# A change to a kernel

A Trainium2 kernel in Tile for eight cores. Each change is traced through the code before it is run; then its result is given, and at the end why.

## The inputs

From the reference program:

~~~python
kernel_name = 'mk_adj_resnorm_d4_adj_r2_82d9f9'
~~~

The reference program's inputs, by name, type and shape, before any split over the cores:

~~~text
x: bfloat16 [4096, 64]
adj: bfloat16 [4096, 4096]
L0_gnn_weight: bfloat16 [64, 64]
L0_gnn_bias: bfloat16 [64]
L1_gnn_W1: bfloat16 [64, 64]
L1_gnn_wih1: bfloat16 [192, 64]
L1_gnn_whh1: bfloat16 [192, 64]
L1_gnn_bih1: bfloat16 [192]
L1_gnn_bhh1: bfloat16 [192]
L1_gnn_W2: bfloat16 [64, 64]
L1_gnn_wih2: bfloat16 [192, 64]
L1_gnn_whh2: bfloat16 [192, 64]
L1_gnn_bih2: bfloat16 [192]
L1_gnn_bhh2: bfloat16 [192]
L2_gnn_W: bfloat16 [64, 64]
L3_gnn_W: bfloat16 [64, 128]
~~~

## The kernel

This version passes the check below. Lines that stand in the diff are not repeated here, as marked.

~~~python
# ... lines 1 to 3 stand in the diff
from concourse import mybir
DT = mybir.dt
# ... lines 6 to 14 stand in the diff
def input_shard_spec():
    return {"adj": (("core_a", "core_b", "hbm"), None)}
def kernel(tc, ins, outs):
    nc = tc.nc
# ... lines 19 to 383 stand in the diff
~~~

## The check

Each version is built for the chip and then run in the instruction-level simulator with its race detector on. The run must end, and the outputs must be finite and agree with the reference within bounds. A version can fail by a data race, a semaphore race, a deadlock, NaN or inf, wrong values, a read of memory that it has not written, or a refusal by the build. The simulator fills memory that was never written with NaN and refuses most reads of bytes that still belong to an earlier tile. Tile gives a tile its slot at its first write; tiles of one tag take their slots in the order in which the code first writes them, while other ready work may be reordered; a deadlock over slots is found when the kernel is built.

## Change 1, to the kernel above

~~~diff
--- before.py
+++ after.py
@@ -1,3 +1,4 @@
+import ml_dtypes
 import numpy as np
 import concourse.bass as bass
 import concourse.tile as tile
@@ -6,9 +7,7 @@
 ALU = mybir.AluOpType
 AF = mybir.ActivationFunctionType
 AX = mybir.AxisListType
-N = 4096
-D = 64
-R = 8
+ET = mybir.EngineType
 NB = 8
 CUT = 100.0
 EPS = 1e-5
@@ -19,365 +18,463 @@
     bf, f32, i16 = DT.bfloat16, DT.float32, DT.int16
     x, adj = ins["x"], ins["adj"]
     out = outs[0]
+    pe = nc.tensor
     eye = np.eye(128, dtype=np.float32)
     tri = np.zeros((128, 128), dtype=np.float32)
     for p in range(128):
         tri[p, :p] = -128.0
     cen = np.kron(np.eye(2), np.eye(64) - 1.0 / 64.0).astype(np.float32)
-    consts_np = np.concatenate([eye, tri, np.full((128, 128), -128.0, np.float32), cen, -128.0 * eye], axis=1)
+    consts_np = np.concatenate(
+        [eye, tri, np.full((128, 128), -128.0, np.float32), -128.0 * eye, cen], axis=1
+    ).astype(ml_dtypes.bfloat16)
     consts_d = nc.inline_tensor(consts_np, name="consts_np")
-    with tc.sbuf_pool(name="big", bufs=1) as big, tc.sbuf_pool(name="work", bufs=2) as work:
+    with (
+        tc.sbuf_pool(name="big", bufs=1) as big,
+        tc.sbuf_pool(name="l0", bufs=3) as l0,
+        tc.sbuf_pool(name="lw", bufs=2) as lw,
+        tc.psum_pool(name="ps", bufs=1) as psp,
+    ):
+        banks = [psp.tile([128, 512], f32, name=f"bank{i}") for i in range(8)]
         consts = big.tile([128, 640], bf, name="consts")
-        nc.gpsimd.dma_start(out=consts[:], in_=consts_d[:])
+        nc.scalar.dma_start(out=consts[:], in_=consts_d[:])
         ident = consts[:, 0:128]
         triw = consts[:, 128:256]
         onesw = consts[:, 256:384]
-        cenw = consts[:, 384:512]
-        m128 = consts[:, 512:640]
+        m128 = consts[:, 384:512]
+        cenw = consts[:, 512:640]
         xall = big.tile([128, NB, 256], bf, name="xall")
         adjr = [big.tile([128, 4, 512], bf, name=f"adjr{a}") for a in range(NB)]
         adjv = adj[:, :].rearrange("(p q) c -> p q c", q=4)
+        sync_order = tc.manual_schedule(engines={ET.SP})
+        sync_order.__enter__()
         for a in reversed(range(NB)):
             nc.sync.dma_start(out=adjr[a][:], in_=adjv[:, :, 512 * a : 512 * a + 512])
-        nc.scalar.dma_start(out=xall[:], in_=x[:, :].rearrange("(a p t) f -> p a (t f)", a=NB, p=128))
+            if a == NB - 2:
+                nc.sync.dma_start(out=xall[:], in_=x[:, :].rearrange("(a p t) f -> p a (t f)", a=NB, p=128))
         xown = big.tile([128, 4, 64], bf, name="xown")
         pid = nc.gpsimd.partition_id()
         nc.gpsimd.dma_start(
             out=xown[:], in_=x[bass.ds(pid * 512, 512), :].rearrange("(p t) f -> p t f", t=4)
         )
-        ones_row = big.tile([2, 256], bf, name="ones_row")
-        nc.vector.memset(ones_row[:], 1.0)
+        zt = big.tile([128, 512], bf, name="zt")
+        nc.vector.memset(zt[:], 0.0)
         ones64 = big.tile([128, 64], bf, name="ones64")
         nc.vector.memset(ones64[:], 1.0)
+        ones2 = big.tile([2, 128], bf, name="ones2")
+        nc.vector.memset(ones2[:], 1.0)
         epst = big.tile([128, 1], f32, name="epst")
         nc.vector.memset(epst[:], EPS)
-        gath = [big.tile([128, NB, 256], bf, name=f"gath{k}") for k in range(5)]
+        gath = [[big.tile([128, NB, 128], bf, name=f"gath{k}{c}") for c in range(2)] for k in range(5)]
         adjT = [big.tile([128, 4, 512], bf, name=f"adjT{a}") for a in range(NB)]
-        def bd_tile(name):
-            t = big.tile([128, 128], bf, name=name)
+        def bd_load(name, n, src):
+            t = big.tile([128, n, 128], bf, name=name)
             nc.gpsimd.memset(t[:], 0.0)
-            return t
-        def bd_fill(t, src, bias=None):
             for h in range(2):
                 s = slice(64 * h, 64 * h + 64)
-                if bias is None:
-                    nc.vector.tensor_copy(t[s, s], src[s, :])
+                nc.sync.dma_start(out=t[s, :, s], in_=src)
+            return t
+        one = lambda w: w[:, :].unsqueeze(1)
+        w0 = bd_load("w0", 1, one(ins["L0_gnn_weight"]))
+        b0 = big.tile([128, 1], bf, name="b0")
+        for h in range(2):
+            nc.sync.dma_start(
+                out=b0[64 * h : 64 * h + 64, :], in_=ins["L0_gnn_bias"][:].rearrange("(f o) -> f o", o=1)
+            )
+        gru_in = []
+        for k in (1, 2):
+            wd = bd_load(f"W{k}", 1, one(ins[f"L1_gnn_W{k}"]))
+            wih = bd_load(f"wih{k}", 3, ins[f"L1_gnn_wih{k}"][:, :].rearrange("(g o) f -> o g f", g=3))
+            whh = bd_load(f"whh{k}", 3, ins[f"L1_gnn_whh{k}"][:, :].rearrange("(g o) f -> o g f", g=3))
+            bt = big.tile([2, 4, 2, 64], bf, name=f"bt{k}")
+            nc.gpsimd.memset(bt[:], 0.0)
+            bi = ins[f"L1_gnn_bih{k}"][:].rearrange("(o g f) -> o g f", o=1, g=3)
+            bh = ins[f"L1_gnn_bhh{k}"][:].rearrange("(o g f) -> o g f", o=1, g=3)
+            for h in range(2):
+                nc.sync.dma_start(out=bt[0:1, 0:3, h, :], in_=bi)
+                nc.sync.dma_start(out=bt[1:2, 0:2, h, :], in_=bh[:, 0:2, :])
+                nc.sync.dma_start(out=bt[1:2, 3, h, :], in_=bh[:, 2, :])
+            gru_in.append((wd, wih, whh, bt))
+        w2 = bd_load("w2", 1, one(ins["L2_gnn_W"]))
+        w3 = bd_load("w3", 2, ins["L3_gnn_W"][:, :].rearrange("o (s f) -> o s f", s=2))
+        sync_order.__exit__(None, None, None)
+        def bview(i, n):
+            return banks[i][:].bitcast(bf)[:, 0:n]
+        def mm(o, lhsT, rhs, start, stop):
+            pe.matmul(o, lhsT=lhsT, rhs=rhs, start=start, stop=stop, skip_group_check=True)
+        w02T = big.tile([128, 256], bf, name="w02T")
+        w02c = big.tile([128, 256], bf, name="w02c")
+        w0c, w2c = w02c[:, 0:128], w02c[:, 128:256]
+        w3c = big.tile([128, 2, 128], bf, name="w3c")
+        gru = []
+        prep = []
+        def prep_a():
+            ps = bview(6, 256)
+            pe.transpose(ps[:, 0:128], w0[:, 0, :], ident)
+            pe.transpose(ps[:, 128:256], w2[:, 0, :], ident)
+            nc.vector.tensor_copy(w02T[:], ps)
+        def prep_b():
+            ps = banks[7][:, 0:256]
+            mm(ps[:, 0:128], w02T[:, 0:128], cenw, True, True)
+            mm(ps[:, 128:256], w02T[:, 128:256], cenw, True, True)
+            nc.vector.tensor_copy(w02c[:], ps)
+        def prep_c():
+            ps = banks[6][:, 0:256]
+            mm(ps[:, 0:128], w3[:, 0, :], cenw, True, True)
+            mm(ps[:, 128:256], w3[:, 1, :], cenw, True, True)
+            nc.vector.tensor_tensor(w3c[:, 0, :], ps[:, 0:128], cenw, op=ALU.add)
+            nc.vector.tensor_copy(w3c[:, 1, :], ps[:, 128:256])
+        prep += [prep_a, prep_b, prep_c]
+        for k in range(2):
+            wd, wih, whh, bt = gru_in[k]
+            wihT = big.tile([128, 384], bf, name=f"wihT{k}")
+            wh = big.tile([128, 3, 128], bf, name=f"wh{k}")
+            WT = big.tile([128, 128], bf, name=f"WT{k}")
+            wi = big.tile([128, 3, 128], bf, name=f"wi{k}")
+            gru.append((wi, wh, bt))
+            def p1(wih=wih, wihT=wihT):
+                ps = bview(7, 384)
+                for g in range(3):
+                    pe.transpose(ps[:, 128 * g : 128 * g + 128], wih[:, g, :], ident)
+                nc.vector.tensor_copy(wihT[:], ps)
+            def p2(whh=whh, wh=wh):
+                ps = bview(6, 384)
+                for g in range(3):
+                    pe.transpose(ps[:, 128 * g : 128 * g + 128], whh[:, g, :], ident)
+                nc.scalar.copy(wh[:].rearrange("p g o -> p (g o)"), ps)
+            def p3(wd=wd, WT=WT):
+                ps = bview(7, 128)
+                pe.transpose(ps, wd[:, 0, :], ident)
+                nc.vector.tensor_copy(WT[:], ps)
+            def p4(WT=WT, wihT=wihT, wi=wi):
+                ps = banks[6][:, 0:384]
+                mm(ps, WT[:], wihT[:], True, True)
+                nc.scalar.copy(wi[:].rearrange("p g o -> p (g o)"), ps)
+            prep += [p1, p2, p3, p4]
+        vl0 = l0.tile([128, 512], bf, name="vl")
+        nc.gpsimd.memset(vl0[:], 0.0)
+        nc.gpsimd.memset(vl0[0:1, :], -CUT)
+        vl = {0: vl0}
+        M, S2, V, W, G = {}, {}, {}, {}, {}
+        agg0 = banks[5][:, 0:256]
+        def tr(k, t):
+            a = NB - 1 - k
+            i = (2 * k + t // 2) % 3
+            if t == 0:
+                M[k] = l0.tile([128, 4, 512], bf, name="m")
+                S2[k] = l0.tile([128, 2, 512], bf, name="s2")
+                V[k] = l0.tile([128, 512], bf, name="v")
+                W[k] = l0.tile([128, 4, 512], i16, name="w")
+            pt = bview(i, 1024).rearrange("p (t n) -> p t n", t=2)
+            for q in range(4):
+                o = 256 * (q % 2) + 128 * (q // 2)
+                pe.transpose(pt[:, t % 2, o : o + 128], adjr[a][:, q, t::4], ident)
+            if t % 2 == 1:
+                dst = adjT[a][:, t - 1 : t + 1, :]
+                if t == 3 and (k == 0 or k % 4 == 3):
+                    nc.vector.tensor_copy(dst, pt)
                 else:
-                    nc.vector.tensor_scalar(t[s, s], src[s, :], bias[s, :], None, op0=ALU.add)
-        def center_fill(t, src):
-            ssum = work.tile([128, 1], f32, name="ssum")
-            nc.vector.reduce_sum(ssum[:], src, axis=AX.X)
-            nmean = work.tile([128, 1], f32, name="nmean")
-            nc.vector.tensor_scalar(nmean[:], ssum[:], -1.0 / 64.0, None, op0=ALU.mult)
-            bd_fill(t, src, nmean)
-        wq = nc.gpsimd
-        with tc.psum_pool(name="wps", bufs=1) as wps:
-            w0 = big.tile([128, 64], bf, name="w0")
+                    nc.scalar.copy(dst, pt)
+        def mask(k, tp):
+            a = NB - 1 - k
+            m = M[k]
+            nc.vector.tensor_scalar(
+                m[:, 2 * tp : 2 * tp + 2, :], adjT[a][:, 2 * tp : 2 * tp + 2, :], 0.0, None, op0=ALU.not_equal
+            )
+            nc.vector.tensor_tensor(S2[k][:, tp, :], m[:, 2 * tp, :], m[:, 2 * tp + 1, :], op=ALU.add)
+            if tp == 1:
+                eng = nc.vector if k == 0 else nc.gpsimd
+                eng.tensor_tensor(V[k][:], S2[k][:, 0, :], S2[k][:, 1, :], op=ALU.add)
+                if k < NB - 1:
+                    vl[k + 1] = l0.tile([128, 512], bf, name="vl")
+                    nc.gpsimd.tensor_tensor(vl[k + 1][:], vl[k][:], V[k][:], op=ALU.add)
+        def chain(k, s):
+            t = 3 - s
+            ch = banks[3 + k % 2][:]
+            if s == 0:
+                mm(ch, onesw, vl[k][:], True, False)
+                mm(ch, triw, V[k][:], False, True)
+            else:
+                mm(ch, m128, M[k][:, t + 1, :], False, True)
+            if t != 0:
+                G[k, t] = l0.tile([128, 512], i16, name="g")
+                nc.scalar.activation(G[k, t][:], ch, AF.Relu)
+            else:
+                nc.vector.scalar_tensor_tensor(W[k][:, t, :], ch, 0.0, M[k][:, t, :], op0=ALU.max, op1=ALU.mult)
+        def gate(k, s):
+            t = 3 - s
+            if t != 0:
+                nc.vector.tensor_tensor(
+                    W[k][:, t, :].bitcast(bf), G[k, t][:].bitcast(bf), M[k][:, t, :], op=ALU.mult
+                )
+        def agg(k, s):
+            t, a = 3 - s, NB - 1 - k
             for h in range(2):
-                wq.dma_start(out=w0[64 * h : 64 * h + 64, :], in_=ins["L0_gnn_weight"][:, :])
-            w0c = bd_tile("w0c")
-            center_fill(w0c, w0[:])
-            b0 = big.tile([1, 2, 64], bf, name="b0")
-            for h in range(2):
-                wq.dma_start(out=b0[:, h, :], in_=ins["L0_gnn_bias"][:].unsqueeze(0))
-            b0s = work.tile([1, 1], f32, name="b0s")
-            nc.vector.reduce_sum(b0s[:], b0[:, 0, :], axis=AX.X)
-            b0m = work.tile([1, 1], f32, name="b0m")
-            nc.vector.tensor_scalar(b0m[:], b0s[:], -1.0 / 64.0, None, op0=ALU.mult)
-            b0c = big.tile([1, 128], bf, name="b0c")
-            nc.vector.tensor_scalar(b0c[:], b0[:].rearrange("o h f -> o (h f)"), b0m[:], None, op0=ALU.add)
-            gru = []
-            for k in (1, 2):
-                Wd = big.tile([128, 64], bf, name=f"Wd{k}")
+                mm(
+                    agg0[64 * h : 64 * h + 64, :], xall[:, a, 64 * t : 64 * t + 64],
+                    W[k][:, t, 256 * h : 256 * h + 256].bitcast(bf),
+                    k == 0 and s == 0, k == NB - 1 and s == 3,
+                )
+        order = {ET.PE, ET.Activation, ET.DVE}
+        with tc.manual_schedule(engines=order):
+            for _ in range(5):
+                mm(banks[7][:], zt[:, 0:128], zt[:], True, True)
+            for t in range(4):
+                tr(0, t)
+            mask(0, 0)
+            mask(0, 1)
+            for t in range(4):
+                tr(1, t)
+            steps = {}
+            for k in range(NB):
+                for s in range(4):
+                    steps[4 * k + (k % 2) + 2 * s] = (k, s)
+            for u in range(39):
+                if u - 2 in steps:
+                    agg(*steps[u - 2])
+                if u in steps:
+                    chain(*steps[u])
+                if u - 1 in steps:
+                    gate(*steps[u - 1])
+                kk, t = u // 4 + 2, u % 4
+                if kk < NB:
+                    tr(kk, t)
+                if t == 0 and kk - 1 < NB:
+                    mask(kk - 1, 1)
+                if t == 3 and kk < NB:
+                    mask(kk, 0)
+                if u >= 26 and prep:
+                    prep.pop(0)()
+            while prep:
+                prep.pop(0)()
+        PN, TF, GT, AG = (4, 6), (4, 6), (2, 3), (0, 1)
+        DPS = 7
+        cs = [slice(0, 128), slice(128, 256)]
+        with (
+            tc.collective(
+                replica_groups=[list(range(8))], shared_outs=[g[:] for gg in gath for g in gg], sems=10
+            ) as cc,
+            tc.manual_schedule(engines={ET.PE}),
+        ):
+            pairs = [(a, t) for a in range(NB) for t in range(4)]
+            left = list(pairs)
+            def fill(n):
+                for _ in range(n):
+                    if left:
+                        a, t = left.pop(0)
+                        for h in range(2):
+                            mm(
+                                banks[DPS][64 * h : 64 * h + 64, 0:256], ones64[:],
+                                adjT[a][:, t, 256 * h : 256 * h + 256], (a, t) == (0, 0), not left,
+                            )
+                    else:
+                        mm(banks[5][:, 0:256], zt[:, 0:128], zt[:, 0:256], True, True)
+            def pn(c):
+                return banks[PN[c]][:, 0:128]
+            def tf(c, i=0):
+                return banks[TF[c]][:].bitcast(bf)[:, 512 + 128 * i : 640 + 128 * i]
+            def gt(c, i):
+                return banks[GT[c]][:, 128 * i : 128 * i + 128]
+            def ag(c):
+                return banks[AG[c]][:, 0:128]
+            def to_feat(node, c, dst, i=0, eng=None):
+                pe.transpose(tf(c, i), node, ident)
+                nc.scalar.copy(dst, tf(c, i))
+            def layer_norm(c, outs_):
+                ss = lw.tile([128, 2], f32, name=f"ss{c}")
                 for h in range(2):
-                    wq.dma_start(out=Wd[64 * h : 64 * h + 64, :], in_=ins[f"L1_gnn_W{k}"][:, :])
-                wT = {}
-                for nm in ("wih", "whh"):
-                    wd = big.tile([64, 3, 2, 64], bf, name=f"{nm}d{k}")
-                    for h in range(2):
-                        wq.dma_start(
-                            out=wd[:, :, h, :],
-                            in_=ins[f"L1_gnn_{nm}{k}"][:, :].rearrange("(g o) f -> o g f", g=3),
-                        )
-                    ps = wps.tile([128, 3, 64], bf, name="wtp")
-                    for g in range(3):
-                        nc.tensor.transpose(
-                            ps[:, g, :], wd[:, g, :, :].rearrange("o h f -> o (h f)"), ident[0:64, 0:64]
-                        )
-                    sb = big.tile([128, 3, 64], bf, name=f"{nm}T{k}")
-                    nc.vector.tensor_copy(sb[:], ps[:])
-                    wT[nm] = sb
-                psw = wps.tile([64, 128], bf, name="wwp")
-                nc.tensor.transpose(psw[:], Wd[:], ident)
-                WT = big.tile([64, 128], bf, name=f"WT{k}")
-                nc.vector.tensor_copy(WT[:], psw[:])
-                psc = wps.tile([128, 192], f32, name="wcp")
-                nc.tensor.matmul(
-                    psc[:], lhsT=WT[:], rhs=wT["wih"][0:64, :, :].rearrange("k g o -> k (g o)"), start=True, stop=True
-                )
-                wi, wh = [], []
-                for g in range(3):
-                    t = bd_tile(f"wi{k}{g}")
-                    bd_fill(t, psc[:, 64 * g : 64 * g + 64])
-                    wi.append(t)
-                    t = bd_tile(f"wh{k}{g}")
-                    bd_fill(t, wT["whh"][:, g, :])
-                    wh.append(t)
-                brz = big.tile([2, 2, 2, 64], bf, name=f"brz{k}")
-                bin_ = big.tile([1, 2, 64], bf, name=f"bin{k}")
-                bhn = big.tile([1, 2, 64], bf, name=f"bhn{k}")
-                bi, bh = ins[f"L1_gnn_bih{k}"], ins[f"L1_gnn_bhh{k}"]
-                for h in range(2):
-                    wq.dma_start(out=brz[0:1, :, h, :], in_=bi[0:128].rearrange("(o g f) -> o g f", o=1, g=2))
-                    wq.dma_start(out=brz[1:2, :, h, :], in_=bh[0:128].rearrange("(o g f) -> o g f", o=1, g=2))
-                    wq.dma_start(out=bin_[:, h, :], in_=bi[128:192].unsqueeze(0))
-                    wq.dma_start(out=bhn[:, h, :], in_=bh[128:192].unsqueeze(0))
-                gru.append((wi, wh, brz, bin_, bhn))
-            w2 = big.tile([128, 64], bf, name="w2")
-            for h in range(2):
-                wq.dma_start(out=w2[64 * h : 64 * h + 64, :], in_=ins["L2_gnn_W"][:, :])
-            w2c = bd_tile("w2c")
-            center_fill(w2c, w2[:])
-            w3 = big.tile([64, 2, 2, 64], bf, name="w3")
-            for h in range(2):
-                wq.dma_start(out=w3[:, :, h, :], in_=ins["L3_gnn_W"][:, :].rearrange("o (s f) -> o s f", s=2))
-            w3c = []
-            for s in range(2):
-                ps = wps.tile([128, 64], bf, name="w3p")
-                nc.tensor.transpose(ps[:], w3[:, s, :, :].rearrange("o h f -> o (h f)"), ident[0:64, 0:64])
-                t = bd_tile(f"w3c{s}")
-                center_fill(t, ps[:])
-                w3c.append(t)
-        with (
-            tc.psum_pool(name="ptp", bufs=2) as ptp,
-            tc.psum_pool(name="pch", bufs=3) as pch,
-            tc.psum_pool(name="pag", bufs=1) as pag,
-            tc.sbuf_pool(name="l0", bufs=3) as l0,
-        ):
-            vl = l0.tile([128, 512], bf, name="vl")
-            nc.vector.memset(vl[:], 0.0)
-            nc.vector.memset(vl[0:1, :], -CUT)
-            agg0 = pag.tile([128, 256], f32, name="agg0")
-            for a in reversed(range(NB)):
-                for tp in range(2):
-                    pt = ptp.tile([128, 2, 512], bf, name="pt")
-                    for t in range(2):
-                        for q in range(4):
-                            nc.tensor.transpose(
-                                pt[:, t, 256 * (q % 2) + 128 * (q // 2) : 256 * (q % 2) + 128 * (q // 2) + 128], adjr[a][:, q, 2 * tp + t :: 4], ident
-                            )
-                    if tp == 0:
-                        nc.scalar.copy(adjT[a][:, 0:2, :], pt[:])
-                    else:
-                        nc.vector.tensor_copy(adjT[a][:, 2:4, :], pt[:])
-                m = l0.tile([128, 4, 512], bf, name="m")
-                nc.vector.tensor_scalar(m[:], adjT[a][:], 0.0, None, op0=ALU.not_equal)
-                s2 = l0.tile([128, 2, 512], bf, name="s2")
-                nc.vector.tensor_tensor(s2[:], m[:, 0:2, :], m[:, 2:4, :], op=ALU.add)
-                v = l0.tile([128, 512], bf, name="v")
-                nc.vector.tensor_tensor(v[:], s2[:, 0, :], s2[:, 1, :], op=ALU.add)
-                ch = pch.tile([128, 512], f32, name="ch")
-                nc.tensor.matmul(ch[:], lhsT=triw, rhs=v[:], start=True, stop=False, skip_group_check=True)
-                nc.tensor.matmul(ch[:], lhsT=onesw, rhs=vl[:], start=False, stop=True, skip_group_check=True)
-                if a > 0:
-                    vl2 = l0.tile([128, 512], bf, name="vl")
-                    nc.vector.tensor_tensor(vl2[:], vl[:], v[:], op=ALU.add)
-                    vl = vl2
-                w = l0.tile([128, 4, 512], i16, name="w")
-                for t in reversed(range(4)):
-                    if t < 3:
-                        nc.tensor.matmul(
-                            ch[:], lhsT=m128, rhs=m[:, t + 1, :], start=False, stop=True, skip_group_check=True
-                        )
-                    if t % 2 == 1:
-                        g = l0.tile([128, 512], i16, name="g")
-                        nc.scalar.activation(g[:], ch[:], AF.Relu)
-                        nc.vector.tensor_tensor(
-                            w[:, t, :].bitcast(bf), g[:].bitcast(bf), m[:, t, :], op=ALU.mult
-                        )
-                    else:
-                        nc.vector.scalar_tensor_tensor(
-                            w[:, t, :], ch[:], 0.0, m[:, t, :], op0=ALU.max, op1=ALU.mult
-                        )
-                    for h in range(2):
-                        nc.tensor.matmul(
-                            agg0[64 * h : 64 * h + 64, :],
-                            lhsT=xall[:, a, 64 * t : 64 * t + 64],
-                            rhs=w[:, t, 256 * h : 256 * h + 256].bitcast(bf),
-                            start=(a == NB - 1 and t == 3),
-                            stop=(a == 0 and t == 0),
-                            skip_group_check=True,
-                        )
-            agg0s = big.tile([128, 256], bf, name="agg0s")
-            nc.scalar.mul(agg0s[:], agg0[:], float(2.0 ** (127 - CUT)))
-        def permT(t):
-            return t.rearrange("p (c h) f -> p c h f", c=2)
-        with (
-            tc.psum_pool(name="pb", bufs=1) as pb,
-            tc.sbuf_pool(name="lw", bufs=2) as lw,
-            tc.collective(replica_groups=[list(range(8))], shared_outs=[g[:] for g in gath], sems=5) as cc,
-        ):
-            def to_feat(node, name):
-                ps = pb.tile([128, 2, 128], bf, name="tf")
-                for c in range(2):
-                    nc.tensor.transpose(ps[:, c, :], node[:, 2 * c : 2 * c + 2, :].rearrange("p h f -> p (h f)"), ident)
-                sb = big.tile([128, 256], bf, name=name)
-                nc.vector.tensor_copy(sb[:], ps[:].rearrange("k c p -> k (c p)"))
-                return sb
-            def node_mm(ps, terms, rank1=None):
-                for c in range(2):
-                    n = len(terms) + (rank1 is not None)
-                    for i, (ft, wt) in enumerate(terms):
-                        nc.tensor.matmul(
-                            ps[:, c, :], lhsT=ft[:, 128 * c : 128 * c + 128], rhs=wt,
-                            start=(i == 0), stop=(i == n - 1), skip_group_check=True,
-                        )
-                    if rank1 is not None:
-                        nc.tensor.matmul(
-                            ps[:, c, :], lhsT=ones_row[0:1, 0:128], rhs=rank1, start=False, stop=True,
-                            skip_group_check=True,
-                        )
-            def layer_norm(ps, name, extra=None):
-                sq = lw.tile([128, 256], bf, name="sq")
-                nc.scalar.activation(sq[:], ps[:].rearrange("p c k -> p (c k)"), AF.Square)
-                ss = lw.tile([128, 4], f32, name="ss")
-                nc.vector.reduce_sum(ss[:], sq[:].rearrange("p (g f) -> p g f", f=64), axis=AX.X)
-                sd = lw.tile([128, 4], f32, name="sd")
+                    sq = lw.tile([128, 64], bf, name=f"sq{c}{h}")
+                    v = pn(c)[:, 64 * h : 64 * h + 64]
+                    nc.vector.scalar_tensor_tensor(
+                        sq[:], v, 1.0, v, op0=ALU.mult, op1=ALU.mult, accum_out=ss[:, h : h + 1]
+                    )
+                sd = lw.tile([128, 2], f32, name=f"sd{c}")
                 nc.scalar.activation(sd[:], ss[:], AF.Sqrt, bias=epst[:], scale=1.0 / 64.0)
-                rs = lw.tile([128, 4], f32, name="rs")
+                rs = lw.tile([128, 2], f32, name=f"rs{c}")
                 nc.vector.reciprocal(rs[:], sd[:])
-                res = []
-                psv = ps[:].rearrange("p c (h f) -> p c h f", h=2)
-                for nm, ex in ((name, None),) + (((name + "s", extra),) if extra is not None else ()):
+                pv = pn(c).rearrange("p (h f) -> p h f", h=2)
+                for o, ex in outs_:
                     sc = rs
                     if ex is not None:
-                        sc = lw.tile([128, 4], f32, name="rse")
+                        sc = lw.tile([128, 2], f32, name=f"rse{c}")
                         nc.vector.tensor_tensor(sc[:], rs[:], ex, op=ALU.mult)
-                    o = big.tile([128, 4, 64], bf, name=nm)
-                    scb = sc[:].rearrange("p (c h) -> p c h", c=2).unsqueeze(3).to_broadcast([128, 2, 2, 64])
-                    nc.vector.tensor_tensor(permT(o[:]), psv, scb, op=ALU.mult)
-                    res.append(o)
-                return res
-            def exchange(k, payload):
+                    nc.vector.tensor_tensor(
+                        o.rearrange("p (h f) -> p h f", h=2), pv,
+                        sc[:].unsqueeze(2).to_broadcast([128, 2, 64]), op=ALU.mult,
+                    )
+            def send(k, c, payload):
                 cc.remote_dma_broadcast_einops(
-                    gath[k][:], payload[:].rearrange("p t f -> p (t f)"), remote_sem=cc.sems[k],
-                    repeat="R p f -> S p R f",
+                    gath[k][c][:], payload, remote_sem=cc.sems[2 * k + c], repeat="R p f -> S p R f"
                 )
-                cc.wait_inc(cc.sems[k], 16, acquire=[gath[k][:]])
-            def spmm(lhs, name="agg", post=None):
-                ps = pb.tile([128, 256], f32, name="agg")
+            def recv(k):
+                for c in range(2):
+                    cc.wait_inc(cc.sems[2 * k + c], 16, acquire=[gath[k][c][:]])
+            def spmm(k, p, c, start, stop):
                 for a in range(NB):
-                    for t in range(4):
+                    for t in range(2):
                         for h in range(2):
-                            nc.tensor.matmul(
-                                ps[64 * h : 64 * h + 64, :], lhsT=lhs(a, t),
-                                rhs=adjT[a][:, t, 256 * h : 256 * h + 256],
-                                start=(a == 0 and t == 0),
-                                stop=(a == NB - 1 and t == 3 and post is None),
-                                skip_group_check=True,
+                            mm(
+                                ag(c)[64 * h : 64 * h + 64, :], gath[k][p][:, a, 64 * t : 64 * t + 64],
+                                adjT[a][:, 2 * p + t, 256 * h + 128 * c : 256 * h + 128 * c + 128],
+                                start and (a, t) == (0, 0), stop and (a, t) == (NB - 1, 1),
                             )
-                if post is not None:
-                    nc.tensor.matmul(ps[:], lhsT=ident, rhs=post, start=False, stop=True, skip_group_check=True)
-                return ps
-            xoT = to_feat(xown, "xoT")
-            pn = pb.tile([128, 2, 128], f32, name="pn")
-            node_mm(pn, [(xoT, cenw), (agg0s, w0c[:])], rank1=b0c[:])
-            (x1,) = layer_norm(pn, "x1")
-            exchange(0, x1)
-            x1T = to_feat(x1, "x1T")
-            dps = spmm(lambda a, t: ones64[:])
-            deg = big.tile([128, 256], f32, name="deg")
-            nc.vector.tensor_scalar(deg[:], dps[:], 1.0, None, op0=ALU.add)
-            rdeg = big.tile([128, 256], f32, name="rdeg")
-            nc.vector.reciprocal(rdeg[:], deg[:])
-            dcl = big.tile([128, 256], f32, name="dcl")
-            nc.vector.tensor_scalar(dcl[:], rdeg[:], 0.0, 1e35, op0=ALU.max, op1=ALU.min)
-            dsq = big.tile([128, 256], f32, name="dsq")
-            nc.scalar.activation(dsq[:], dcl[:], AF.Sqrt)
-            dinv = big.tile([128, 256], f32, name="dinv")
-            nc.vector.scalar_tensor_tensor(dinv[:], deg[:], 0.0, dsq[:], op0=ALU.is_gt, op1=ALU.mult)
-            dinvb = big.tile([128, 256], bf, name="dinvb")
-            nc.vector.tensor_copy(dinvb[:], dinv[:])
-            dnp = pb.tile([128, 2, 128], bf, name="tf")
-            for c in range(2):
-                nc.tensor.transpose(dnp[:, c, :], dinvb[:, 128 * c : 128 * c + 128], ident)
-            dnode = big.tile([128, 4], f32, name="dnode")
-            nc.vector.tensor_copy(
-                dnode[:].rearrange("p (c h) -> p c h", c=2),
-                dnp[:].rearrange("p c (h f) -> p c h f", h=2)[:, :, :, 0],
-            )
-            def gru_layer(k, g, hT):
-                wi, wh, brz, bin_, bhn = gru[k]
-                pr = pb.tile([128, 256], f32, name="pr")
-                pz = pb.tile([128, 256], f32, name="pz")
-                pi = pb.tile([128, 256], f32, name="pi")
-                ph = pb.tile([128, 256], f32, name="ph")
-                fl = lambda t: t.rearrange("o h f -> o (h f)")
-                for i, ps in ((0, pr), (1, pz)):
-                    nc.tensor.matmul(ps[:], lhsT=fl(brz[:, i, :, :]), rhs=ones_row[:], start=True, stop=False, skip_group_check=True)
-                    nc.tensor.matmul(ps[:], lhsT=wh[i][:], rhs=hT[:], start=False, stop=False, skip_group_check=True)
-                nc.tensor.matmul(pi[:], lhsT=fl(bin_[:]), rhs=ones_row[0:1, :], start=True, stop=False, skip_group_check=True)
-                nc.tensor.matmul(ph[:], lhsT=fl(bhn[:]), rhs=ones_row[0:1, :], start=True, stop=False, skip_group_check=True)
-                nc.tensor.matmul(ph[:], lhsT=wh[2][:], rhs=hT[:], start=False, stop=True, skip_group_check=True)
-                hn = lw.tile([128, 256], f32, name="hn")
-                nc.vector.tensor_copy(hn[:], ph[:])
-                ag = spmm(lambda a, t: gath[g][:, a, 64 * t : 64 * t + 64])
-                ags = lw.tile([128, 256], bf, name="ags")
-                nc.vector.tensor_copy(ags[:], ag[:])
-                for i, ps in ((0, pr), (2, pi), (1, pz)):
-                    nc.tensor.matmul(ps[:], lhsT=wi[i][:], rhs=ags[:], start=False, stop=True, skip_group_check=True)
-                r = lw.tile([128, 256], f32, name="r")
-                nc.scalar.activation(r[:], pr[:], AF.Sigmoid)
-                z = lw.tile([128, 256], bf, name="z")
-                nc.scalar.activation(z[:], pz[:], AF.Sigmoid)
-                omz = lw.tile([128, 256], bf, name="omz")
-                nc.scalar.activation(omz[:], pz[:], AF.Sigmoid, scale=-1.0)
-                t1 = lw.tile([128, 256], f32, name="t1")
-                nc.vector.tensor_tensor(t1[:], r[:], hn[:], op=ALU.mult)
-                t2 = lw.tile([128, 256], f32, name="t2")
-                nc.vector.tensor_tensor(t2[:], t1[:], pi[:], op=ALU.add)
-                zx = lw.tile([128, 256], bf, name="zx")
-                nc.vector.tensor_tensor(zx[:], z[:], hT[:], op=ALU.mult)
-                n = lw.tile([128, 256], bf, name="n")
+            def node(name):
+                return big.tile([128, 2, 128], bf, name=name)
+            def feat(name):
+                return big.tile([128, 256], bf, name=name)
+            xoT = feat("xoT")
+            xown2 = xown[:].rearrange("p (c h) f -> p c (h f)", c=2)
+            for c in range(2):
+                pe.transpose(tf(c), xown2[:, c, :], ident)
+                nc.vector.tensor_scalar(xoT[:, cs[c]], tf(c), b0[:], None, op0=ALU.add)
+            agg0s = feat("agg0s")
+            for c in range(2):
+                (nc.scalar.mul if c else nc.vector.tensor_scalar_mul)(
+                    agg0s[:, cs[c]], agg0[:, cs[c]], float(2.0 ** (127 - CUT))
+                )
+            x1, x1T = node("x1"), feat("x1T")
+            for c in range(2):
+                mm(pn(c), xoT[:, cs[c]], cenw, True, False)
+                mm(pn(c), agg0s[:, cs[c]], w0c, False, True)
+            for c in range(2):
+                layer_norm(c, [(x1[:, c, :], None)])
+                send(0, c, x1[:, c, :])
+            recv(0)
+            fill(9)
+            for c in range(2):
+                to_feat(x1[:, c, :], c, x1T[:, cs[c]])
+            def gru_pre(k, c, hT):
+                wi, wh, bt = gru[k]
+                for i in range(4):
+                    mm(gt(c, i), bt[:, i, :, :].rearrange("o h f -> o (h f)"), ones2[:], True, False)
+                    if i != 2:
+                        mm(gt(c, i), wh[:, min(i, 2), :], hT[:, cs[c]], False, i == 3)
+            def gru_post(k, c, hT):
+                wi, wh, bt = gru[k]
+                ags = lw.tile([128, 128], bf, name=f"ags{c}")
+                nc.vector.tensor_copy(ags[:], ag(c))
+                for i in (0, 2, 1):
+                    mm(gt(c, i), wi[:, i, :], ags[:], False, True)
+                r = lw.tile([128, 128], f32, name=f"r{c}")
+                nc.scalar.activation(r[:], gt(c, 0), AF.Sigmoid)
+                z = lw.tile([128, 128], bf, name=f"z{c}")
+                nc.scalar.activation(z[:], gt(c, 1), AF.Sigmoid)
+                omz = lw.tile([128, 128], bf, name=f"omz{c}")
+                nc.scalar.activation(omz[:], gt(c, 1), AF.Sigmoid, scale=-1.0)
+                t1 = lw.tile([128, 128], f32, name=f"t1{c}")
+                nc.vector.tensor_tensor(t1[:], r[:], gt(c, 3), op=ALU.mult)
+                t2 = lw.tile([128, 128], f32, name=f"t2{c}")
+                nc.vector.tensor_tensor(t2[:], t1[:], gt(c, 2), op=ALU.add)
+                zx = lw.tile([128, 128], bf, name=f"zx{c}")
+                nc.vector.tensor_tensor(zx[:], z[:], hT[:, cs[c]], op=ALU.mult)
+                n = lw.tile([128, 128], bf, name=f"n{c}")
                 nc.scalar.activation(n[:], t2[:], AF.Tanh)
-                t3 = lw.tile([128, 256], bf, name="t3")
+                t3 = lw.tile([128, 128], bf, name=f"t3{c}")
                 nc.vector.tensor_tensor(t3[:], omz[:], n[:], op=ALU.mult)
                 return t3, zx
-            t3, zx = gru_layer(0, 0, x1T)
-            pn1 = pb.tile([128, 2, 128], f32, name="pn")
-            node_mm(pn1, [(zx, ident), (t3, ident)])
-            h1 = big.tile([128, 4, 64], bf, name="h1")
-            nc.vector.tensor_scalar(
-                permT(h1[:]), pn1[:].rearrange("p c (h f) -> p c h f", h=2), 0.0, None, op0=ALU.max
-            )
-            exchange(1, h1)
-            h1T = to_feat(h1, "h1T")
-            t3, zx = gru_layer(1, 1, h1T)
-            hp = lw.tile([128, 256], bf, name="hp")
-            nc.vector.tensor_tensor(hp[:], t3[:], zx[:], op=ALU.add)
-            hr = lw.tile([128, 256], bf, name="hr")
-            nc.vector.tensor_scalar(hr[:], hp[:], 0.0, None, op0=ALU.max)
-            pn2 = pb.tile([128, 2, 128], f32, name="pn")
-            node_mm(pn2, [(x1T, cenw), (hr, cenw)])
-            x2, y2 = layer_norm(pn2, "x2", dnode[:])
-            exchange(2, y2)
-            x2T = to_feat(x2, "x2T")
-            y2T = to_feat(y2, "y2T")
-            ag = spmm(lambda a, t: gath[2][:, a, 64 * t : 64 * t + 64], post=y2T[:])
-            ags = lw.tile([128, 256], bf, name="ags")
-            nc.vector.tensor_tensor(ags[:], ag[:], dinv[:], op=ALU.mult)
-            pn3 = pb.tile([128, 2, 128], f32, name="pn")
-            node_mm(pn3, [(x2T, cenw), (ags, w2c[:])])
-            (x3,) = layer_norm(pn3, "x3")
-            exchange(3, x3)
-            x3T = to_feat(x3, "x3T")
-            ag = spmm(lambda a, t: gath[3][:, a, 64 * t : 64 * t + 64])
-            ags = lw.tile([128, 256], bf, name="ags")
-            nc.vector.tensor_tensor(ags[:], ag[:], rdeg[:], op=ALU.mult)
-            pn4 = pb.tile([128, 2, 128], f32, name="pn")
-            node_mm(pn4, [(x3T, cenw), (x3T, w3c[0][:]), (ags, w3c[1][:])])
-            (x4,) = layer_norm(pn4, "x4")
-            exchange(4, x4)
-            nc.sync.dma_start(
-                out=out[:, :].rearrange("(a p t) f -> p a (t f)", a=NB, p=128), in_=gath[4][:]
-            )
+            for c in range(2):
+                gru_pre(0, c, x1T)
+            fill(7)
+            for c in range(2):
+                spmm(0, 0, c, True, False)
+            spmm(0, 1, 0, False, True)
+            tz = [gru_post(0, 0, x1T)]
+            spmm(0, 1, 1, False, True)
+            tz.append(gru_post(0, 1, x1T))
+            fill(4)
+            h1, h1T = node("h1"), feat("h1T")
+            for c in range(2):
+                t3, zx = tz[c]
+                mm(pn(c), zx[:], ident, True, False)
+                mm(pn(c), t3[:], ident, False, True)
+                nc.vector.tensor_scalar(h1[:, c, :], pn(c), 0.0, None, op0=ALU.max)
+                send(1, c, h1[:, c, :])
+                fill(4)
+            recv(1)
+            for c in range(2):
+                to_feat(h1[:, c, :], c, h1T[:, cs[c]])
+            for c in range(2):
+                gru_pre(1, c, h1T)
+            fill(len(left))
+            deg = big.tile([128, 256], f32, name="deg")
+            rdeg = big.tile([128, 256], f32, name="rdeg")
+            dcl = big.tile([128, 256], f32, name="dcl")
+            dsq = big.tile([128, 256], f32, name="dsq")
+            dinv = big.tile([128, 256], f32, name="dinv")
+            dinvb = big.tile([128, 256], bf, name="dinvb")
+            nc.vector.tensor_scalar(deg[:], banks[DPS][:, 0:256], 1.0, None, op0=ALU.add)
+            for c in range(2):
+                nc.vector.reciprocal(rdeg[:, cs[c]], deg[:, cs[c]])
+            nc.vector.tensor_scalar(dcl[:], rdeg[:], 0.0, 1e35, op0=ALU.max, op1=ALU.min)
+            nc.scalar.activation(dsq[:], dcl[:], AF.Sqrt)
+            nc.vector.scalar_tensor_tensor(dinv[:], deg[:], 0.0, dsq[:], op0=ALU.is_gt, op1=ALU.mult)
+            nc.vector.tensor_copy(dinvb[:], dinv[:])
+            dnode = big.tile([128, 2, 2], f32, name="dnode")
+            for c in range(2):
+                spmm(1, 0, c, True, False)
+            spmm(1, 1, 0, False, True)
+            for c in range(2):
+                pe.transpose(tf(c, 1), dinvb[:, cs[c]], ident)
+                nc.vector.tensor_copy(dnode[:, c, :], tf(c, 1).rearrange("p (h f) -> p h f", h=2)[:, :, 0])
+            tz = [gru_post(1, 0, h1T)]
+            spmm(1, 1, 1, False, True)
+            tz.append(gru_post(1, 1, h1T))
+            x2, y2, x2T, y2T = node("x2"), node("y2"), feat("x2T"), feat("y2T")
+            for c in range(2):
+                mm(pn(c), x1T[:, cs[c]], cenw, True, False)
+            fill(4)
+            for c in range(2):
+                t3, zx = tz[c]
+                hp = lw.tile([128, 128], bf, name=f"hp{c}")
+                nc.vector.tensor_tensor(hp[:], t3[:], zx[:], op=ALU.add)
+                hr = lw.tile([128, 128], bf, name=f"hr{c}")
+                nc.vector.tensor_scalar(hr[:], hp[:], 0.0, None, op0=ALU.max)
+                mm(pn(c), hr[:], cenw, False, True)
+                fill(2)
+            for c in range(2):
+                layer_norm(c, [(y2[:, c, :], dnode[:, c, :]), (x2[:, c, :], None)])
+                send(2, c, y2[:, c, :])
+            recv(2)
+            fill(4)
+            for c in range(2):
+                to_feat(y2[:, c, :], c, y2T[:, cs[c]])
+                to_feat(x2[:, c, :], c, x2T[:, cs[c]], i=1)
+            fill(6)
+            def tail(k, scale, w):
+                for c in range(2):
+                    spmm(k, 0, c, k != 2, False)
+                for c in range(2):
+                    spmm(k, 1, c, False, True)
+                    ags = lw.tile([128, 128], bf, name=f"ags{c}")
+                    nc.vector.tensor_tensor(ags[:], ag(c), scale[:, cs[c]], op=ALU.mult)
+                    if c == 0:
+                        a0 = ags
+                    else:
+                        fill(1)
+                    if c == 1:
+                        mm(pn(0), a0[:], w, False, True)
+                        fill(2)
+                        mm(pn(1), ags[:], w, False, True)
+                fill(6)
+            for c in range(2):
+                mm(ag(c), ident, y2T[:, cs[c]], True, False)
+                mm(pn(c), x2T[:, cs[c]], cenw, True, False)
+            tail(2, dinv, w2c)
+            x3, x3T = node("x3"), feat("x3T")
+            for c in range(2):
+                layer_norm(c, [(x3[:, c, :], None)])
+                send(3, c, x3[:, c, :])
+            recv(3)
+            for c in range(2):
+                to_feat(x3[:, c, :], c, x3T[:, cs[c]])
+            for c in range(2):
+                mm(pn(c), x3T[:, cs[c]], w3c[:, 0, :], True, False)
+            fill(8)
+            tail(3, rdeg, w3c[:, 1, :])
+            x4 = node("x4")
+            for c in range(2):
+                layer_norm(c, [(x4[:, c, :], None)])
+                send(4, c, x4[:, c, :])
+            recv(4)
+            outv = out[:, :].rearrange("(a p c h) f -> c p a (h f)", a=NB, p=128, c=2)
+            for c in range(2):
+                (nc.scalar if c else nc.sync).dma_start(out=outv[c], in_=gath[4][c][:])
~~~

### Trace

1. The hunks in order.
- Head: `ml_dtypes` and `ET` come in, `N`, `D`, `R` go.
- Constants: stored as bf16, loaded by `nc.scalar.dma_start`, with `m128` and `cenw` swapped.
- PSUM: one pool of eight tiles, `banks[0..7]`, each [128, 512] f32.
- Loads: `xall` and the weights move to the SP queue, which has a manual order.
- `gath`: now [5][2] tiles of [128, 8, 128].
- Weights: `bd_load`, `bt`, `prep` steps in banks 6 and 7.
- Layer 0: `tr`, `mask`, `chain`, `gate`, `agg`, ordered over 39 trips.
- Collective part: ten semaphores, halves `c`, banks PN/TF 4 and 6, GT 2 and 3, AG 0 and 1, DPS 7.
- `layer_norm`: sum of squares by one vector instruction with `accum_out`.
- GRU: four gate groups per half in one bank. Output: two DMAs.

2. Constants. `.astype(ml_dtypes.bfloat16)` matches the bf16 tile, so the ScalarE-queue DMA needs no cast. Columns 384:512 hold `-128.0 * eye` and 512:640 hold `cen`, as the new slices say. Closed.

3. Weights. `w0` [64,64] becomes [64,1,64] and lands in `t[s, :, s]`, the diagonal blocks, after `nc.gpsimd.memset(t[:], 0.0)`. `prep_a` and `prep_b` give w0 @ cen. `prep_c` uses `w3` as lhsT, giving w3.T @ cen, and adds `cenw` to part 0, which replaces the old separate term. Each pair there is complete in one matmul, so a second start in the bank loses nothing. In `bt`, row 0 holds bih in slots 0..2 and row 1 holds bhh in 0, 1 and 3. The rest is zero. Closed.

4. Do the layer 0 steps collide? `4 * k + (k % 2) + 2 * s` gives 0,2,4,6 for k=0, 5,7,9,11 for k=1, 8..14 for k=2, and 29,31,33,35 for k=7. Even k takes even trips and odd k odd ones, so no key repeats. The last `agg` is at u=37, inside `range(39)`. Chain banks are 3 and 4; k=2 starts bank 3 at u=8, after k=0 ended at 6. The transposes use 0..2.

5. Is there a slot cycle under the manual order? `M[k]` is first written at u=4k-5. `M[k-3]` is last read at 4k-6 or 4k-5, and in one trip `chain` stands before `mask`. `W[k]` is first written from 4k+1 on, while `W[k-3]` is last read at 4k-4 or 4k-3. `V[k]` is written at 4k-4, long after `V[k-3]` was read at 4k-12 or 4k-11. `g` is consumed one trip after it is written. Three slots suffice for each. Closed.

6. Accumulation in `agg0`: the start is true for k=0, s=0 only, once per half h, in different quadrants. Bank 5 has no other writer until `fill` runs out of pairs, after `agg0s` was read. Sound. The degree sum in bank 7 likewise starts only at (0,0).

7. Exchange: each `(k, c)` has its own `cc.sems[2 * k + c]` and its own gather tile, and each wait names that tile in `acquire`. Indices 0..9 fit `sems=10`. Payload half c holds t = 2c and 2c+1; `spmm` reads `gath[k][p]` with `adjT[a][:, 2 * p + t, ...]`. Consistent.

8. The `layer_norm` read. `v = pn(c)[:, 64 * h : 64 * h + 64]` lies in bank 4 or 6. The instruction is `nc.vector.scalar_tensor_tensor(sq[:], v, 1.0, v, op0=ALU.mult, op1=ALU.mult, accum_out=...)`. Both tensor inputs are in PSUM. The Trainium skill's PSUM page says that a VectorE instruction may take at most one tensor input from PSUM, and that with two the second is read as zeros with no error. By that rule the sum is 0, `sd` is sqrt(1e-5), and the rows are scaled by about 316 instead of being normalised. Whether the builder refuses the pair or the simulator reads both truly cannot be told from the printed lines. On the chip this is a wrong value.

9. The GRU bank. `gt(c, i)` is `banks[GT[c]][:, 128 * i : 128 * i + 128]`, so four groups share one 2 KiB bank on the same quadrants. `gru_pre` runs:
- i=0: bias with start True, then `wh[:, 0, :]` added.
- i=1: bias with start True, then `wh[:, 1, :]` added.
- i=2: bias with start True.
- i=3: bias with start True, then `wh[:, 2, :]` added.

The PSUM page says a start clears the written bits of the whole bank over the quadrants written, data kept. After i=3 only columns 384:512 have their bits set. Groups 0, 1 and 2 are still open.

10. `gru_post` then issues `mm(gt(c, i), wi[:, i, :], ags[:], False, True)` for i = 0, 2, 1. The bits of those columns are clear, so each overwrites. Does another write set them between? `fill` goes to bank 7 or 5, `spmm` to 0 or 1, the `dnode` transposes to 4 or 6 and the other half's gate matmuls to the other of banks 2 and 3, so none does. Thus `gt(c, 0)` loses the bias and wh·h, `gt(c, 1)` the same, and `gt(c, 2)` the input bias. Group 3 is whole. `skip_group_check=True` on every `mm` leaves no group check to object. The PE keeps program order, so this happens on every schedule. The old code had `pr`, `pz`, `pi`, `ph` as separate tiles, each in its own bank.

11. Would the loss show? In the first GRU layer h is a normalised vector of order one, so wh·h is a real part of the reset and update gates. z weighs both `zx` and `t3`. Both GRU layers are hit, and the result feeds all later layers.

12. Other shared banks. `tf` is in the upper half of the PN banks, and a transpose clears the bank's bits. For x2 and x3 the `to_feat` calls precede the opening `mm(pn(c), ...)`, and the `dnode` transposes run before `pn` opens for x2. The first `tf` for `xoT` also precedes. In `tail(2, ...)` the group in `ag` was opened by `ident, y2T`, and `k != 2` suppresses a second start. Closed.

13. Weighing. No race, semaphore fault or slot cycle was found. The cleared written bits in banks 2 and 3 are certain and yield finite wrong gates. The two PSUM inputs of `layer_norm` come earlier and either corrupt the normalisation, again with finite values, or might be refused by the build. The forecast is finite wrong values.

Verdict before the run: it gives wrong values (chance of passing: 15 in 100).

### Result

The version was refused by the build.

~~~text
AssertionError: scalar_tensor_tensor: in0 and in1 cannot both be in PSUM; an instruction reads at most one non-scalar input from PSUM (copy one to SBUF first)
~~~

## Trying a fix

Step 8 found it: the message's `in0` and `in1` are both `v`, a slice of `pn(c)`. One SBUF copy must feed both inputs. Steps 9 and 10 name a second fault: each GRU bank needs one start, at `i == 0`.

~~~diff
--- before.py
+++ after.py
@@ -282,7 +282,9 @@
             def layer_norm(c, outs_):
                 ss = lw.tile([128, 2], f32, name=f"ss{c}")
+                sv = lw.tile([128, 128], f32, name=f"sv{c}")
+                nc.vector.tensor_copy(sv[:], pn(c))
                 for h in range(2):
                     sq = lw.tile([128, 64], bf, name=f"sq{c}{h}")
-                    v = pn(c)[:, 64 * h : 64 * h + 64]
+                    v = sv[:, 64 * h : 64 * h + 64]
                     nc.vector.scalar_tensor_tensor(
                         sq[:], v, 1.0, v, op0=ALU.mult, op1=ALU.mult, accum_out=ss[:, h : h + 1]
@@ -346,5 +348,5 @@
                 wi, wh, bt = gru[k]
                 for i in range(4):
-                    mm(gt(c, i), bt[:, i, :, :].rearrange("o h f -> o (h f)"), ones2[:], True, False)
+                    mm(gt(c, i), bt[:, i, :, :].rearrange("o h f -> o (h f)"), ones2[:], i == 0, False)
                     if i != 2:
                         mm(gt(c, i), wh[:, min(i, 2), :], hT[:, cs[c]], False, i == 3)
~~~

Both inputs of the square now lie in SBUF. The start at `i == 0` clears the bank; the other bias matmuls find clear bits, overwrite, and leave all four groups able to accumulate. The two `sv` tags add 2 KiB per partition, which fits. The remaining risk is the meaning of `accum_out` on this instruction, and lines after `layer_norm` that the build had not reached. Passing is more likely than not. Chance of passing: 77 in 100.

The patched version read memory that it had not written, or went out of bounds.

~~~text
concourse.bass_interp.WorkerFailure: Worker process crashed during simulation: 1 (exit code 1), 2 (exit code 1), 3 (exit code 1), 4 (exit code 1), 5 (exit code 1), 6 (exit code 1), 7 (exit code 1), 8 (exit code 1)
Worker 1 raised RuntimeError: Attempt to read data for sbuf tensor s2_273 (id: 69) accessed memory that's uninitialized
(The other workers' errors are in this exception's `raised`, and on stderr.)
~~~

### A second try, on top of the first

The build now passes, so the first fault is gone and another that it hid shows. The message's `s2_273` is an `s2` tile read before it is wholly written. Before the loop, the code calls `mask(0, 0)` and `mask(0, 1)`, but after `tr(1, t)` no mask. In the loop `kk` starts at 2: `u = 0` calls `mask(1, 1)`, and the first `mask(kk, 0)`, at `u = 3`, is for block 2. `mask(1, 0)` is never called. So `S2[1][:, 0, :]` stays unwritten when `mask(1, 1)` adds both halves into `V[1]`, and `M[1][:, 0:2, :]` would be read unwritten by `chain` and `gate`. The fault is the missing call in the new order. A repair must write these halves before trip 0; right after block 1's transposes is where the rhythm of the other blocks puts it.

~~~diff
--- before.py
+++ after.py
@@ -225,4 +225,5 @@
             for t in range(4):
                 tr(1, t)
+            mask(1, 0)
             steps = {}
             for k in range(NB):
~~~

With `mask(1, 0)` every block from 0 to 7 gets both halves of `M` and `S2` before `V` is formed. The call needs only `adjT[6][:, 0:2, :]`, copied by then, and a second of three slots, so no slot cycle arises. A recount of the later tiles finds none left unwritten. What the first run never reached remains: `accum_out`, the exchanges, and the error bounds. Chance of passing: 76 in 100.

The patched version passed the check.

The run confirms the patched version in the simulator; it was not run on a chip. The SBUF copy and `mask(1, 0)` cure their faults and keep `accum_out` and the pipeline, at the price of one extra vector copy per call. The `i == 0` hunk was not tested alone. The first try says that one SBUF copy "must feed both inputs"; one of the two inputs from SBUF is enough, as the message says. The second cause says a repair "must write these halves before trip 0"; before `mask(1, 1)` inside that trip is enough.

## Why change 1 failed

The deciding rule is the operand limit on the Trainium skill's PSUM page: one VectorE instruction takes at most one tensor input from PSUM, and one view passed twice counts as two. The old kernel squared on ScalarE and reduced `sq` from SBUF, so it never formed the pair.

The second fault falls under the check's rule against reading memory that was never written: a software pipeline whose loop starts late needs every earlier call made before what it writes is first read. The old loop masked the whole of `adjT[a]` in one instruction per block, so no half could be left out.

For the gate banks, the PSUM page's rule is that a start clears the written bits of the whole bank over the quadrants written. Separate `pr`, `pz`, `pi` and `ph` tiles protected the old code. No run showed what the extra starts do.

On a chip. The build refuses this version, so no program exists and nothing reaches a chip.

The trace in hindsight. Step 8 quoted the right line and the right rule and left a refusal open; the skill page speaks only of a second input read as zeros, and the message settles it. Its sentence "On the chip this is a wrong value" is false for this version, since no program is built. Step 13 then forecast finite wrong values, which is false. The check's own list includes a refusal by the build, and a refusal precedes any value, so it deserved the higher rank once a broken operand rule was found.

Step 5 is incomplete, and step 13's ranking inherits the gap. It gave the first write of `M[k]` as u=4k-5, which for k=1 is u=-1, a trip that `range(39)` does not have. Evaluating the formula at k=1 and looking for the call before the loop would have shown the gap; the first try missed it too.

Steps 9 and 10 hold by the PSUM page. The patched version has one start per gate bank in each `gru_pre`.

To carry over. When an elementwise VectorE instruction is rewritten to read PSUM directly, count its tensor inputs from PSUM, counting one view passed twice as two, and treat two as a build refusal. When a step is moved into a software-pipelined loop, evaluate its trip formula for the lowest indices and confirm that the prologue covers each one below zero.
